# A change to a kernel

A Trainium2 kernel in raw Bass. Each change is traced through the code before it is run; then its result is given, and at the end why.

## The inputs

The reference program's inputs, by name, type and shape:

~~~text
L0_attn_x: float32 [4, 1024, 256]
L0_attn_w_attn: float32 [768, 256]
L0_attn_w_proj: float32 [256, 256]
L0_ffn_gate_w: float32 [8, 256]
L0_ffn_gate_b: float32 [8]
L0_ffn_expert_bias: float32 [8]
L0_ffn_w1: float32 [8, 256, 1024]
L0_ffn_b1: float32 [8, 1024]
L0_ffn_w2: float32 [8, 1024, 256]
L0_ffn_b2: float32 [8, 256]
~~~

## The kernel

This version passes the check below. Parts that the changes do not touch are left out, as marked.

~~~python
from contextlib import ExitStack
import concourse.bass as bass
from concourse import mybir
F32 = mybir.dt.float32
F16 = mybir.dt.float16
BF16 = mybir.dt.bfloat16
I32 = mybir.dt.int32
ALU = mybir.AluOpType
ACT = mybir.ActivationFunctionType
X_AX = mybir.AxisListType.X
AX_XY = mybir.AxisListType.XY
B, T, D = 4, 1024, 256
NT = B * T
NC = NT // 128
CPB = T // 128
H = 16
E = 8
F = 1024
NS = NT // 128 + E - 1
XSH = 10
R = 8
LAG = 12
NR = 8
NP = (NS + 4) // 5
NW = 8 * E
EXP = 255 << 23
C_ID, C_MASK, C_ME, C_MH, C_ONE, C_WT, C_SL, C_PK, C_T, C_N = (
    0, 128, 256, 258, 266, 274, 282, 282 + 5 * NP, 282 + 10 * NP, 283 + 10 * NP)
D_N = 72
D_P, D_SL, D_ID, D_N16 = (0, 1024, 1024 + 32 * NS, 1056 + 32 * NS)
RND = float(3 << 22)
class Count:
    def __init__(self, sem):
        self.sem, self.n = sem, 0
    def up(self):
        self.n += 1
        return self.sem
def on(c):
    return 0 <= c < NC
def n_inter(c):
    return c - c // CPB
def n_state(c):
    return c + 1 - (c + 1) // CPB
def program(nc, x, wall, wp, gb, eb, w1, b1, w2, b2, cst, cst2, cst3, tri, out):
    ctx = ExitStack()
    with ctx:
        def sb(name, shape, dt):
            return ctx.enter_context(nc.sbuf_tensor(name, shape, dt))
        def sem(name):
            return ctx.enter_context(nc.semaphore(name))
        PSS = {i: ctx.enter_context(nc.psum_tensor(f"ps{i}", [128, 1024 if i == 3 else 512], F32))
               for i in (0, 1, 2, 3, 5, 6, 7)}
        PS = [PSS[i][:, 0:512] if i != 4 else PSS[3][:, 512:1024] for i in range(8)]
        W = sb("W", [128, E * 8192], F16)
        ST = sb("ST", [128, 4096], F32)
        CT = sb("CT", [128, C_N], F32)
        XR = [sb(f"XR{i}", [128, 512], F32) for i in range(R)]
        xT = [sb(f"xT{i}", [128, 512], F16) for i in range(2)]
        WA = sb("WA", [128, 2, 2, 776], F16)
        AR = sb("AR", [128, 8960], F32)
        L = sb("L", [128, NC, E], F32)
        GBE = sb("GBE", [128, 2, E], F32)
# ... lines 63 to 67 left out
        DN = sb("DN", [128, 16], F32)
# ... lines 69 to 74 left out
        MX = sb("MX", [128, E, 2], F32)
        MM = sb("MM", [2, E], F32)
        MMD = sb("MMD", [2, E, 2], F32)
        BM = sb("BM", [128, E], F32)
        BMD = sb("BMD", [8, 9], F32)
        EM = sb("EM", [128, E, 2], F32)
        EB = sb("EB", [128, E], F32)
        EH = sb("EH", [128, E], I32)
        SC = sb("SC", [128, E, 2], I32)
        SB = sb("SB", [128, E], I32)
        TAs = sb("TAs", [128, E, 2], I32)
        ni = sb("ni", [128, 4], I32)
        SV = sb("SV", [128, 2], I32)
        def ar(a, n, dt=F32):
            v = AR[:, a:a + n]
            return v if dt == F32 else v.bitcast(dt)
        def cc(a, n, p=128):
            return CT[0:p, a:a + n]
        def sv(i):
            return SV[:, i:i + 1].bitcast(F32)
        QK = [ar(512 * i, 512) for i in range(2)]
        QM = [ar(2048 + 512 * i, 512).rearrange("p (g o n) -> p g o n", g=2, o=2) for i in range(2)]
        S32 = [ar(3072 + 512 * i, 512) for i in range(4)]
        KT32 = [ar(5120 + 256 * i, 256) for i in range(2)]
        YT1 = ar(5632, 512)
        Y32 = ar(6144, 256)
        YT2 = ar(6400, 256)
        XN = ar(6656, 256)
        V32 = [ar(6912 + 512 * i, 512).rearrange("p (h e) -> p h e", h=16) for i in range(2)]
        T32 = ar(7936, 512).rearrange("p (g h e) -> p g h e", g=2, h=8)
        WPF = ar(8448, 512).rearrange("p (k n) -> p k n", k=2)
        X16 = [t[:, 0:256].bitcast(F16) for t in XR]
        WF = ar(0, 1552).rearrange("p (k n) -> p k n", k=2)
        SQ = ar(1552, 776, BF16).rearrange("p (k n) -> p k n", k=2)
        ONF = ar(3200, 128)
        ON2 = ar(1888, 128)[0:2, :]
        TRI = ar(3328, 128)
        ID32 = cc(C_ID, 128)
        PSC = [PS[i] for i in (2, 3, 4, 7)]
        def psc(c, r):
            return PS[0] if c == NC - 1 and r == 0 else PSC[r]
        def py(c):
            return PS[3] if c == NC - 1 else PS[2]
        PMX = PS[1][0:2, 264:392]
        PMA = PS[1][:, 392:394]
        PBX = PS[7][0:8, 0:128]
        PBA = PS[7][:, 128:136]
        PX = PS[0][:, 256:512].bitcast(F16)
        msk = cc(C_MASK, 128).rearrange("p (o n) -> p o n", o=1).broadcast_to((128, 4, 128))
        mh = cc(C_MH, 8).rearrange("p (o h z) -> p o h z", o=1, z=1).broadcast_to((128, 2, 8, 17))
        par = cc(C_ME, 2).rearrange("p (g o n) -> p g o n", g=1, n=1).broadcast_to((128, 2, 2, 128))
        VA = ST[:, 0:2048]
        RT = ar(1024, 1024)
        RST = RT[:, 0:D_N]
        TT = RT[:, 72:144]
        TTC = TT.rearrange("p (e c) -> p e c", e=E)
        OX = RT[:, 144:180].bitcast(BF16)
        OXC = OX.rearrange("p (e c) -> p e c", e=E)
        OA = RT[:, 180:308].bitcast(BF16).rearrange("p (c e) -> p c e", e=E)
        R1, R2 = (RT[:, o:o + 64].rearrange("p (c e) -> p c e", e=E) for o in (308, 372))
        M1 = RT[:, 436:444]
        RO, KS, OB = (RT[:, 444 + 32 * i:476 + 32 * i] for i in range(3))
        PL, KT = (RT[:, 540 + 16 * i:556 + 16 * i].bitcast(F16) for i in range(2))
        NSF, CSF, NX, GBS = (RT[:, 572 + 8 * i:580 + 8 * i] for i in range(4))
        BAS = RT[:, 604:608].bitcast(BF16)
        C16 = VA[:, 0:D_N16 // 2].bitcast(F16)
        PLX = C16[:, D_P:D_P + 1024].rearrange("p (n c) -> p n c", c=8)
        SLX = C16[:, D_SL:D_SL + 32 * NS].rearrange("p (s c) -> p s c", c=32)
        IDX = C16[:, D_ID:D_ID + 32]
        EQS = VA[:, 1152:1776].bitcast(F16).rearrange("p (s c) -> p s c", c=32)
        RB8 = VA[:, 1776:1904].bitcast(BF16).rearrange("p (c e) -> p c e", e=E)
        PRK = PS[1][:, 400:472].rearrange("p (e c) -> p e c", e=E)
        WAF = WA[:, :, :, :].rearrange("p l k n -> p (l k n)")
        GE = WAF[:, 1248:1248 + 14 * 5 * NP].bitcast(F32).rearrange("p (s e) -> p s e", e=7)
        ESF, ESP = (WAF[:, o:o + 10 * NP].bitcast(F32) for o in (1810, 1890))
        IDZ, IDP = (WAF[:, o:o + 2 * NS].bitcast(F32) for o in (1970, 2050))
        PKF = WAF[:, 2130:2130 + 2 * NP].bitcast(F32)
        AO = [t[:, :].bitcast(F16).rearrange("p (n c) -> p n c", c=8) for t in XR[0:4]]
        wt = cc(C_WT, 8)
        NG = 6
        XG = [ar(o, 512) for o in (0, 512, 1024, 1536, 7168, 7680)]
        B2 = ar(2048, 2048)
        OUT = [ar(4096 + i * 256, 256) for i in range(3)]
        RB = [ar(4864 + i * 256, 256) for i in range(3)]
        es, ids = (ar(6656 + i * NS, NS, I32) for i in range(2))
        pk = ar(6656 + 2 * NS, NP, I32)
        XT16 = [ar(6144 + i * 256, 256, F16) for i in range(2)]
        H32 = [ST[:, i * 512:(i + 1) * 512] for i in range(2)]
        HH = [ST[:, 2048 + i * 256:2304 + i * 256].bitcast(F16) for i in range(4)]
        HL2 = [ST[:, 3072 + i * 256:3328 + i * 256].bitcast(F16) for i in range(4)]
        PT = PS[6][:, 0:256].bitcast(F16)
        scr = nc.dram_tensor("scr", [NT, 512], F32, kind="Internal").ap()
        outr = out.rearrange("b t d -> (b t) d")
        xr = x.rearrange("b t d -> (b t) d")
        def bc(ap, n):
            return ap.rearrange("p (c o) -> p c o", o=1).broadcast_to((128, ap.shape[1], n))
        def bm(ap, n):
            return ap.rearrange("p (o c) -> p o c", o=1).broadcast_to((128, n, ap.shape[1]))
        def quarter(n):
            return (w1, w2)[n % 8 // 4][n // 8][:, n % 4 * 512:n % 4 * 512 + 512]
        def staged(n, half):
            o = half * 2048 + n % 4 * 512
            return ST[:, o:o + 512]
        def weights(n):
            ex, i, q = n // 8, n % 8 // 4, n % 4
            src = staged(n, 1)
            if i == 0:
                o = ex * 8192 + q * 512
                return src, W[:, o:o + 512], W[:, o + 2048:o + 2560]
            o = ex * 8192 + 4096 + q * 1024
            w = W[:, o:o + 1024].rearrange("p (f l n) -> p f l n", f=2, l=2)
            return src.rearrange("p (f n) -> p f n", f=2), w[:, :, 0], w[:, :, 1]
        def eights(p, first):
            g = (p - first) // 8
            return g if (p - first) % 8 == 0 and 0 <= g < NC // 8 else None
        def new_quarters(p):
            def done(p):
                return max(0, min(2 * (p - 4) + 2 * max(p - NC, 0), NW))
            return range(done(p - 1), done(p))
        def experts(engine, tile, unit, s, n):
            n = min(n, NS - s)
            _, v = nc.values_load_multi_w_load_instructions(
                tile[0:1, s:s + n], engines=(engine,), min_val=0, max_val=(E - 1) * unit,
                skip_runtime_bounds_check_because="a slot's expert is a sum of E - 1 comparisons, each 0 or 1")
            return {s + i: v[i] for i in range(n)}
        d_x = [sem(f"d_x{i}") for i in range(R)]
        d_scr = [sem(f"d_scr{i}") for i in range(R)]
        d_wall = [sem(f"d_wall{k}") for k in range(2)]
        d_wp, d_cst, d_tri, d_small, d_cst2, d_b2 = (
            sem(n) for n in ("d_wp", "d_cst", "d_tri", "d_small", "d_cst2", "d_b2"))
        d_wm = [sem(f"d_wm{i}") for i in range(4)]
        d_ws = [sem(f"d_ws{i}") for i in range(4)]
        d_gat = [sem(f"d_gat{i}") for i in range(NG)]
        d_sca = [sem(f"d_sca{i}") for i in range(3)]
        p_ones, p_id, p_one16, p_tri, p_v32 = (sem(n) for n in ("p_ones", "p_id", "p_one16", "p_tri", "p_v32"))
        t_bmx, v_bmd, t_bma, v_eb1 = (sem(n) for n in ("t_bmx", "v_bmd", "t_bma", "v_eb1"))
        v_sq, a_sq, t_sq, v_sv, a_wa, v_wa, v_bm = (sem(n) for n in ("v_sq", "a_sq", "t_sq", "v_sv", "a_wa", "v_wa", "v_bm"))
        names = ("sums", "na", "nn", "nb", "xh", "xl", "xt", "xTc", "qk", "relu", "exp", "phi", "km", "sc", "pv", "ktr", "kt",
                 "vg", "vh", "lg", "in", "st", "t32", "y1", "yt1", "y", "yt2", "y2", "pr", "res")
        S = {n: sem(f"s_{n}") for n in names}
        s_ = [sem(f"s_s{i}") for i in range(4)]
        v_wmx, a_wsc, a_whi, p_wlo = (sem(n) for n in ("v_wmx", "a_wsc", "a_whi", "p_wlo"))
        v_mx, t_mx, v_mm, t_mxa, v_sc, v_ffn = (sem(n) for n in ("v_mx", "t_mx", "v_mm", "t_mxa", "v_sc", "v_ffn"))
        p_tt, p_carry, v_ro, p_pl = (sem(n) for n in ("p_tt", "p_carry", "v_ro", "p_pl"))
# ... lines 219 to 224 left out
        def sync(e):
            def load_x(c):
                if c >= R:
                    e.wait_ge(d_scr[c % R], 16 * (c // R))
                e.dma_start(XR[c % R][:, 256:512], xr[c * 128:(c + 1) * 128, :]).then_inc(d_x[c % R], 16)
            def load_max(n):
                if n >= 4:
                    e.wait_ge(v_wmx, n - 3)
                e.dma_start(staged(n, 0), quarter(n)).then_inc(d_wm[n % 4], 16)
            def load_split(n):
                if n >= 4:
                    e.wait_ge(p_wlo, n - 3)
                e.dma_start(staged(n, 1), quarter(n)).then_inc(d_ws[n % 4], 16)
            load_x(0)
            load_x(1)
            for k in range(2):
                e.dma_start(WF[:, k, :], wall[:, k, :]).then_inc(d_wall[k], 16)
            e.dma_start(CT[:, :], cst).then_inc(d_cst, 16)
            e.dma_start(TRI, tri).then_inc(d_tri, 16)
            e.dma_start(GBE[:, 0, :], gb).then_inc(d_small, 16)
            e.dma_start(GBE[:, 1, :], eb).then_inc(d_small, 16)
            e.dma_start(B1[:, :, :], b1).then_inc(d_small, 16)
            for n in range(4):
                load_max(n)
            for c in range(2, 4):
                load_x(c)
            e.dma_start(WPF, wp).then_inc(d_wp, 16)
            for c in range(4, R):
                load_x(c)
            for n in range(4):
                load_split(n)
            for p in range(NC + 5):
                c = p - 5
                if on(c):
                    e.wait_ge(S["res"], c + 1)
                    e.dma_start(scr[c * 128:(c + 1) * 128, :], XR[c % R][:, :]).then_inc(d_scr[c % R], 16)
                for n in (2 * p + 2, 2 * p + 3):
                    if 4 <= n < NW:
                        load_max(n)
                if p == 2:
                    e.wait_ge(v_wa, 2)
                    e.dma_start(RST, cst2).then_inc(d_cst2, 16)
                if p == NC:
                    e.wait_ge(v_wmx, NW)
                    e.dma_start(C16, cst3).then_inc(d_c16, 16)
                for n in new_quarters(p + 1):
                    if n >= 4:
                        load_split(n)
                if on(c) and c + R < NC:
                    load_x(c + R)
            e.dma_start(B2, b2).then_inc(d_b2, 16)
        def tensor(e):
            def warm(n):
                for _ in range(n):
                    e.matmul(PS[6][:, 384:512], one16[:, :], one16[:, :], start=True, stop=True)
            e.wait_ge(p_one16, 1)
            warm(64)
            for k in range(2):
# ... lines 283 to 286 left out
                for i in range(2):
                    a = e.matmul(PS[3 + i][:, 0:388], one16[:, :], SQ[:, k, i * 388:(i + 1) * 388],
                                 start=(k == 0), stop=(k == 1))
            a.then_inc(t_sq, 1)
            warm(36)
            def xt(c):
                e.wait_ge(S["xl"], c + 1)
                if c == 0:
                    e.wait_ge(p_id, 1)
                if c >= 1:
                    e.wait_ge(S["phi"], c)
                for i in range(4):
                    a = e.transpose(PX[:, i * 128:(i + 1) * 128], X16[c % R][:, i * 128:(i + 1) * 128], id16[:, :])
                a.then_inc(S["xt"], 1)
            def x_part(c, l, k):
                return xT[c % 2][:, l * 256 + k * 128:l * 256 + (k + 1) * 128]
# ... lines 303 to 333 left out
            def ktr(c):
                e.wait_ge(S["phi"], c + 1)
                for g in range(2):
                    a = e.transpose(PS[0][:, g * 128:(g + 1) * 128], QK[c % 2][:, 256 + g * 128:384 + g * 128], ID32)
                a.then_inc(S["ktr"], 1)
            def scores(c):
# ... lines 340 to 348 left out
                for g in range(2):
                    for r in range(4):
                        rows = slice(32 * r, 32 * r + 32)
                        a = e.matmul(psc(c, r)[:, g * 256:(g + 1) * 256], QK[c % 2][rows, 256 + g * 128:384 + g * 128],
                                     QM[c % 2][rows, g], start=True, stop=True)
                a.then_inc(S["sc"], 1)
            def inter(c):
                if c % CPB == 0:
                    return
                e.wait_ge(S["t32"], n_state(c - 1))
                e.wait_ge(S["y1"], c)
                for g in range(2):
                    for i in range(2):
                        j = 2 * g + i
                        a = e.matmul(PS[5][:, j * 128:(j + 1) * 128], T32[:, g, 4 * i:4 * i + 4, :],
                                     QK[c % 2][:, g * 128:(g + 1) * 128], start=(j == 0), stop=True,
                                     skip_group_check=True)
                a.then_inc(S["in"], 1)
            def pv(c):
# ... lines 368 to 370 left out
                for i in range(2):
                    e.wait_ge(s_[2 * i], c + 1)
                    e.wait_ge(s_[2 * i + 1], c + 1)
                    for g in range(2):
                        for t in range(2):
                            for o in range(2):
                                j, b = 2 * g + i, 2 * t + o
                                a = e.matmul(PS[5][32 * b:32 * b + 32, j * 128:(j + 1) * 128],
                                             V32[c % 2][:, 8 * g + 4 * i + b, :],
                                             S32[2 * i + t][:, (2 * g + o) * 128:(2 * g + o + 1) * 128],
                                             start=(c % CPB == 0 and j == 0), stop=True, skip_group_check=True)
                a.then_inc(S["pv"], 1)
            def st(c):
                if c % CPB == CPB - 1:
                    return
                e.wait_ge(S["kt"], c + 1)
                e.wait_ge(S["vh"], c + 1)
                if n_state(c) > 1:
                    e.wait_ge(S["t32"], n_state(c) - 1)
                for g in range(2):
                    a = e.matmul(PS[6][:, g * 136:(g + 1) * 136], KT32[c % 2][:, g * 128:(g + 1) * 128],
                                 V32[c % 2][:, 8 * g:8 * g + 8, 0:17], start=(c % CPB == 0 and g == 0),
                                 stop=True, skip_group_check=True)
                a.then_inc(S["st"], 1)
            def yt1(c):
                e.wait_ge(S["y1"], c + 1)
                if c == 0:
                    e.wait_ge(v_eb1, 1)
                if c == NC - 1:
                    e.wait_ge(s_[1], NC)
                else:
                    e.wait_ge(s_[0], min(c + 2, NC - 1))
                    if c >= 1:
                        e.wait_ge(S["res"], c)
                for j in range(4):
                    a = e.transpose(py(c)[:, j * 128:(j + 1) * 128], YT1[:, j * 128:(j + 1) * 128], ID32)
                a.then_inc(S["yt1"], 1)
            def yt2(c):
                e.wait_ge(S["y"], c + 1)
                for k in range(2):
                    a = e.transpose(py(c)[:, k * 128:(k + 1) * 128], Y32[:, k * 128:(k + 1) * 128], ID32)
                a.then_inc(S["yt2"], 1)
            def pr(c):
                e.wait_ge(S["y2"], c + 1)
                if c == 0:
                    e.wait_ge(d_wp, 16)
                for k in range(2):
                    a = e.matmul(py(c)[:, 256:512], YT2[:, k * 128:(k + 1) * 128], WPF[:, k, :],
                                 start=(k == 0), stop=(k == 1))
                a.then_inc(S["pr"], 1)
            def place(g):
                e.wait_ge(v_ox, g + 1)
                if g == 0:
                    e.wait_ge(p_tri, 1)
                n = min(8 * g + 12, NC)
                e.wait_ge(S["vh"], n)
                e.wait_ge(S["lg"], n)
                e.matmul(PRK, one16[:, :], OXC, start=True, stop=False)
                e.matmul(PRK[:, :, 0:8], tri16[:, :], OA[:, 8 * g:8 * g + 8, :].rearrange("p c e -> p e c"),
                         start=False, stop=True).then_inc(t_rk, 1)
            def mx(p):
                if p % 4 or not 1 <= p // 4 <= E:
                    return
                ex = p // 4 - 1
                e.wait_ge(v_mx, ex + 1)
                e.wait_ge(S["vh"], min(p - 1, NC))
                e.wait_ge(S["lg"], min(p - 1, NC))
                e.transpose(PMX, MX[:, ex, :], ID32).then_inc(t_mx, 1)
            def mxa(p):
                if p % 4 or not 1 <= p // 4 <= E:
                    return
                ex = p // 4 - 1
                e.wait_ge(v_mm, ex + 1)
                if ex == 0:
                    e.wait_ge(p_ones, 2)
                e.matmul(PMA, ON2, MMD[:, ex, :], start=True, stop=True).then_inc(t_mxa, 1)
            for p in range(NC + 1):
                if on(p - 3):
# ... lines 449 to 461 left out
                if p == 2:
                    e.wait_ge(v_bmd, 1)
                    e.wait_ge(p_ones, 1)
                    e.matmul(PBA, ONF[0:8, :], BMD[:, 0:8], start=True, stop=True).then_inc(t_bma, 1)
                if on(p - 4):
                    yt1(p - 4)
# ... lines 468 to 491 left out
            pr(NC - 3)
            e.wait_ge(S["t32"], n_state(NC - 2))
            warm(30)
            yt1(NC - 2)
# ... lines 496 to 511 left out
            def tx(s):
                e.wait_ge(d_gat[s % NG], 16 * (s // NG + 1))
                x16 = XG[s % NG][:, 0:256].bitcast(F16)
                for i in range(4):
                    a = e.transpose(PT[:, i * 128:(i + 1) * 128], x16[:, i * 128:(i + 1) * 128], id16[:, :])
                a.then_inc(t_tx, 1)
            at, packs = {}, []
            def expert(s):
                if s == 0:
                    _, v = nc.values_load_multi_w_load_instructions(
                        pk[0:1, :], engines=(mybir.EngineType.PE,), min_val=0, max_val=(1 << 15) - 1,
                        skip_runtime_bounds_check_because="five experts of three bits each")
                    packs.extend(v)
                at[s] = e.snap(packs[s // 5] & (7 << 3 * (s % 5)))
            def place_of(s):
                return at[s] * (8192 >> 3 * (s % 5))
# ... lines 528 to 544 left out
            def g2(s, f):
                h, fs = 2 * s + f // 4, slice(f % 4 * 128, f % 4 * 128 + 128)
                if f % 4 == 0:
                    e.wait_ge(v_hl, h + 1)
                off = 4096 + f * 512
                for src, w in ((HH, 512), (HL2, 256)):
                    a = e.matmul(PS[4 + s % 2][:, 0:w], src[h % 4][:, fs], W[:, off:off + 57344 + w][:, bass.ds(place_of(s), w)],
                                 start=(f == 0 and w == 512), stop=(f == 7), skip_group_check=True)
                if f == 3:
                    a.then_inc(t_hd, 1)
                if f == 7:
                    a.then_inc(t_g2, 1)
# ... lines 557 to 559 left out
            for t in range(8 * NS + LAG):
                s, f = t // 8, t % 8
                if s < NS:
                    g1(s, f)
                    if f == 2 and s + 1 < NS:
                        tx(s + 1)
                    if f == 4 and s + 1 < NS:
                        expert(s + 1)
                if t >= LAG:
                    g2((t - LAG) // 8, (t - LAG) % 8)
        def vector(e):
            def sums(c):
                e.wait_ge(d_x[c % R], 16 * (c // R + 1))
                if c >= 1:
                    e.wait_ge(S["na"], c)
                e.bn_stats(st6[:, :], XR[c % R][:, 256:512]).then_inc(S["sums"], 1)
            def na(c):
                e.wait_ge(S["sums"], c + 1)
                if c >= 4:
                    e.wait_ge(S["nn"], c // 2 - 1)
                e.bn_aggr(mv[:, c % 4, :], st6[:, :]).then_inc(S["na"], 1)
            def nb(c):
                e.wait_ge(S["nn"], c // 2 + 1)
                if c >= 1:
                    e.wait_ge(S["xl"], c)
                e.tensor_scalar(XN, XR[c % R][:, 256:512], mv[:, c % 4, 0:1],
                                rsn[:, c // 2 % 2, 0, c % 2:c % 2 + 1],
                                ALU.subtract, ALU.mult).then_inc(S["nb"], 1)
# ... lines 588 to 593 left out
            nb(0)
            e.wait_ge(t_sq, 1)
            e.tensor_reduce(nv[:, 0:1], PSS[3][:, :].rearrange("p (i n) -> p i n", i=2)[:, :, 0:388], AX_XY,
                            ALU.max).then_inc(dv.up(), 1)
# ... lines 598 to 602 left out
            e.wait_ge(dv.sem, dv.n)
            e.tensor_scalar(SV[:, 0:1], ni[:, 0:1], EXP, None, ALU.bitwise_and).then_inc(v_sv, 1)
            e.wait_ge(v_sv, 1)
            e.tensor_scalar(SV[:, 1:2], SV[:, 0:1], -1.0, 244.0 * 2 ** 23, ALU.mult, ALU.add).then_inc(v_sv, 1)
# ... lines 607 to 610 left out
            e.wait_ge(d_small, 48)
            e.tensor_reduce(BM[:, :], B1[:, :, :], X_AX, ALU.max, apply_absolute_value=True).then_inc(v_bm, 1)
            def largest_b1():
                e.wait_ge(t_bmx, 1)
                e.tensor_reduce(BMD[:, 8:9], PBX, X_AX, ALU.max).then_inc(dv.up(), 1)
                e.wait_ge(dv.sem, dv.n)
                e.tensor_scalar(BMD[:, 0:8], cc(C_ID, 8, 8), BMD[:, 8:9], None, ALU.mult).then_inc(v_bmd, 1)
            def exponent_b1():
                e.wait_ge(t_bma, 1)
                e.tensor_scalar(EB[:, :], PBA, 2.0 ** -47, 2.0 ** 113, ALU.max, ALU.min).then_inc(v_eb1, 1)
                e.wait_ge(v_eb1, 1)
                e.tensor_scalar(EB[:, :].bitcast(I32), EB[:, :].bitcast(I32), EXP, None,
                                ALU.bitwise_and).then_inc(dv.up(), 1)
                e.wait_ge(dv.sem, dv.n)
                e.tensor_scalar(EB[:, :].bitcast(I32), EB[:, :].bitcast(I32), float(1 << 23), None,
                                ALU.add).then_inc(dv.up(), 1)
                e.wait_ge(dv.sem, dv.n)
            def phi(c):
                e.wait_ge(S["exp"], c + 1)
                e.scalar_tensor_tensor(QK[c % 2], PS[0][:, :], 1.0, QK[c % 2], ALU.min, ALU.add).then_inc(S["phi"], 1)
            def s_mask(c, r):
                e.wait_ge(S["sc"], c + 1)
                if c >= 1:
                    e.wait_ge(S["pv"], c)
                e.tensor_tensor(S32[r].rearrange("p (b n) -> p b n", b=4),
                                psc(c, r)[:, :].rearrange("p (b n) -> p b n", b=4), msk, ALU.mult).then_inc(s_[r], 1)
            def t32(c):
                if c % CPB == CPB - 1:
                    return
                e.wait_ge(S["st"], n_state(c))
                if n_inter(c) > 0:
                    e.wait_ge(S["in"], n_inter(c))
                e.tensor_tensor(T32[:, :, :, 0:17], PS[6][:, 0:272].rearrange("p (g h e) -> p g h e", g=2, h=8),
                                mh, ALU.mult).then_inc(S["t32"], 1)
            def y(c):
                o = py(c)[:, :].rearrange("p (h e) -> p h e", h=16)
                d = DN[:, :].rearrange("p (h o) -> p h o", o=1)
                e.wait_ge(S["yt1"], c + 1)
                e.tensor_scalar(d, o[:, :, 16:17], 1e-6, None, ALU.add).then_inc(dv.up(), 1)
                e.wait_ge(dv.sem, dv.n)
                e.reciprocal(DN[:, :], DN[:, :]).then_inc(dv.up(), 1)
                e.wait_ge(dv.sem, dv.n)
                if c >= 1:
                    e.wait_ge(S["yt2"], c)
                e.tensor_tensor(Y32.rearrange("p (h e) -> p h e", h=16), o[:, :, 0:16],
                                d.broadcast_to((128, 16, 16)), ALU.mult).then_inc(S["y"], 1)
            def res(c):
                xb = XR[c % R]
                e.wait_ge(S["pr"], c + 1)
                e.tensor_tensor(xb[:, 256:512], py(c)[:, 256:512], xb[:, 256:512], ALU.add).then_inc(S["res"], 1)
            def w_max(n):
                if n >= NW:
                    return
                ex = n // 8
                e.wait_ge(d_wm[n % 4], 16 * (n // 4 + 1))
                e.tensor_reduce(MX8[:, n % 8 // 4, n % 4:n % 4 + 1], staged(n, 0), X_AX, ALU.max,
                                apply_absolute_value=True).then_inc(v_wmx, 1)
                if n % 8 == 7:
                    e.wait_ge(v_wmx, n + 1)
                    e.tensor_reduce(MX[:, ex, :], MX8[:, :, :], X_AX, ALU.max).then_inc(v_mx, 1)
            def largest(p):
                if p % 4 or not 1 <= p // 4 <= E:
                    return
                e.wait_ge(t_mx, p // 4)
                m = MM[:, p // 4 - 1:p // 4]
                e.tensor_reduce(m, PMX, X_AX, ALU.max).then_inc(dv.up(), 1)
                e.wait_ge(dv.sem, dv.n)
                e.tensor_scalar(MMD[:, p // 4 - 1, :], cc(C_ID, 2, 2), m, None, ALU.mult).then_inc(v_mm, 1)
            def scale(p):
                if p % 4 or not 1 <= p // 4 <= E:
                    return
                ex = p // 4 - 1
                m = PMA
                e.wait_ge(t_mxa, ex + 1)
                e.tensor_scalar(m, PMA, 2.0 ** -47, 2.0 ** 113, ALU.max, ALU.min).then_inc(v_sc, 1)
                e.wait_ge(v_sc, 3 * ex + 1)
                e.tensor_scalar(m.bitcast(I32), m.bitcast(I32), EXP, None, ALU.bitwise_and).then_inc(v_sc, 1)
                e.wait_ge(v_sc, 3 * ex + 2)
                e.tensor_scalar(SC[:, ex, :], m.bitcast(I32), -1.0, 268.0 * 2 ** 23,
                                ALU.mult, ALU.add).then_inc(v_sc, 1)
            def scales_ffn():
# ... lines 692 to 704 left out
                e.tensor_tensor(B1S[:, :].rearrange("p (x f) -> p x f", x=E), B1[:, :, :],
                                SB[:, :].bitcast(F32).rearrange("p (x o) -> p x o", o=1).broadcast_to((128, E, 8)),
                                ALU.mult).then_inc(v_ffn, 1)
            def pick_a(g):
                if g == 0:
                    e.wait_ge(d_cst2, 16)
                    e.tensor_tensor(GBS, GBE[:, 0, :], GBE[:, 1, :], ALU.add).then_inc(dv.up(), 1)
                    e.wait_ge(dv.sem, dv.n)
                e.wait_ge(S["lg"], 8 * g + 8)
                e.tensor_tensor(R1, L[:, 8 * g:8 * g + 8, :], bm(GBS, 8), ALU.add).then_inc(dv.up(), 1)
                e.wait_ge(dv.sem, dv.n)
                e.tensor_reduce(M1, R1, X_AX, ALU.max).then_inc(dv.up(), 1)
            def pick_b():
                e.wait_ge(dv.sem, dv.n)
                e.tensor_tensor(R1, R1, bc(M1, E), ALU.is_equal).then_inc(dv.up(), 1)
                e.wait_ge(dv.sem, dv.n)
                e.tensor_tensor(R1, R1, wt.rearrange("p (o e) -> p o e", o=1).broadcast_to((128, 8, E)),
                                ALU.mult).then_inc(dv.up(), 1)
            def pick_c(g):
                e.wait_ge(dv.sem, dv.n)
                e.tensor_reduce(M1, R1, X_AX, ALU.max).then_inc(dv.up(), 1)
                e.wait_ge(dv.sem, dv.n)
                e.tensor_tensor(OA[:, 8 * g:8 * g + 8, :], bc(M1, E),
                                wt.rearrange("p (o e) -> p o e", o=1).broadcast_to((128, 8, E)),
                                ALU.is_equal).then_inc(v_o16, 1)
            def ahead(g):
                if g < 3:
                    e.wait_ge(p_tt, g + 1)
                else:
                    e.wait_ge(v_o16, g + 1)
                    e.tensor_copy(TTC[:, :, 1:9],
                                  OA[:, 8 * g:8 * g + 8, :].rearrange("p c e -> p e c")).then_inc(dv.up(), 1)
                    e.wait_ge(dv.sem, dv.n)
                if g >= 1:
                    e.wait_ge(t_rk, g)
                    e.wait_ge(p_carry, g)
                e.tensor_tensor_scan(OX, RST, TT, 0.0, ALU.mult, ALU.add).then_inc(v_ox, 1)
            def bases():
                e.wait_ge(t_rk, 4)
                e.tensor_scalar(NX, PRK[:, :, 8], 63.5, 1.0 / 128, ALU.add, ALU.mult).then_inc(dv.up(), 1)
                e.wait_ge(dv.sem, dv.n)
                e.tensor_scalar(NSF, NX, RND, RND, ALU.add, ALU.subtract).then_inc(dv.up(), 1)
                e.wait_ge(dv.sem, dv.n)
                e.tensor_tensor_scan(CSF, cc(C_ONE, 8), NSF, 0.0, ALU.mult, ALU.add).then_inc(dv.up(), 1)
                e.wait_ge(dv.sem, dv.n)
                e.tensor_tensor(BAS, CSF, NSF, ALU.subtract).then_inc(dv.up(), 1)
                e.wait_ge(dv.sem, dv.n)
            def own(g):
                e.wait_ge(t_rk, g + 1)
                e.tensor_tensor(R2, PRK[:, :, 0:8].rearrange("p e c -> p c e"), OA[:, 8 * g:8 * g + 8, :],
                                ALU.mult).then_inc(v_own, 1)
            def own_sum(g):
                e.wait_ge(v_own, g + 1)
                e.tensor_reduce(RO[:, 8 * g:8 * g + 8], R2, X_AX, ALU.add).then_inc(v_ro, 1)
            def own_slot(g):
                ro, ks, ob = (t[:, 8 * g:8 * g + 8] for t in (RO, KS, OB))
                e.wait_ge(v_ro, g + 1)
                e.tensor_scalar(ob, ro, -63.5, 1.0 / 128, ALU.add, ALU.mult).then_inc(dv.up(), 1)
                e.wait_ge(dv.sem, dv.n)
                e.tensor_scalar(ks, ob, RND, RND, ALU.add, ALU.subtract).then_inc(dv.up(), 1)
                e.wait_ge(dv.sem, dv.n)
                e.scalar_tensor_tensor(PL[:, 8 * g:8 * g + 8], ks, -128.0, ro, ALU.mult, ALU.add).then_inc(dv.up(), 1)
# ... lines 767 to 780 left out
            def places(g):
                e.wait_ge(d_scr[g], 16 * (NC // R))
                e.wait_ge(d_c16, 16)
                if g < 3:
                    e.wait_ge(p_pl, g + 1)
                else:
                    e.wait_ge(dv.sem, dv.n)
                e.tensor_tensor(AO[g], PLX, bm(PL[:, 8 * g:8 * g + 8], 128), ALU.is_equal).then_inc(v_ao, 1)
            def first_slots():
                e.wait_ge(v_wmx, NW)
                e.tensor_tensor(RB8, OA, bm(BAS, NC), ALU.mult).then_inc(dv.up(), 1)
                e.wait_ge(dv.sem, dv.n)
                e.tensor_reduce(OB, RB8, X_AX, ALU.add).then_inc(dv.up(), 1)
                e.wait_ge(dv.sem, dv.n)
                e.wait_ge(p_pl, 3)
                e.tensor_tensor(KT, KS, OB, ALU.add).then_inc(dv.up(), 1)
            def to_slots():
                e.wait_ge(dv.sem, dv.n)
                e.tensor_tensor(EQS, SLX, bm(KT, NS), ALU.is_equal).then_inc(dv.up(), 1)
                e.wait_ge(dv.sem, dv.n)
                e.tensor_tensor(EQS, EQS, bm(IDX, NS), ALU.mult).then_inc(v_eq, 1)
# ... lines 802 to 864 left out
            res(NC - 1)
            e.tensor_tensor(GE, bc(cc(C_SL, 5 * NP), 7), bm(CSF[:, 0:7], 5 * NP), ALU.is_ge).then_inc(dv.up(), 1)
            e.wait_ge(dv.sem, dv.n)
            e.tensor_reduce(ESF, GE, X_AX, ALU.add).then_inc(dv.up(), 1)
# ... lines 869 to 874 left out
            e.scalar_tensor_tensor(ids[:, :], pid, 2048.0, IDP, ALU.add, ALU.subtract).then_inc(v_ids, 1)
            e.tensor_tensor(ESP, ESF, cc(C_PK, 5 * NP), ALU.mult).then_inc(dv.up(), 1)
            e.wait_ge(dv.sem, dv.n)
            e.tensor_reduce(PKF, ESP.rearrange("p (j i) -> p j i", i=5), X_AX, ALU.add).then_inc(dv.up(), 1)
# ... lines 879 to 883 left out
            def expert(s):
                if s % NR == 0:
                    at.update(experts(mybir.EngineType.DVE, es, 1, s, NR))
            def bias(s, q):
                h = 2 * s + q
                if h == 0:
                    e.wait_ge(v_ffn, 1)
                e.wait_ge(t_g1, h + 1)
                if h >= 2:
                    e.wait_ge(v_hl, h - 1)
                b = B1S[:, bass.ds(at[s] * 8 + 4 * q, 4)].rearrange("p (f o) -> p f o", o=1).broadcast_to((128, 4, 128))
                e.scalar_tensor_tensor(H32[h % 2].rearrange("p (f n) -> p f n", f=4),
                                       PS[h % 4][:, :].rearrange("p (f n) -> p f n", f=4),
                                       TAs[:, :, 0][:, bass.ds(at[s], 1)].bitcast(F32), b,
                                       ALU.mult, ALU.add).then_inc(v_h, 1)
            def low(h):
                e.wait_ge(a_hh, h + 1)
                if h >= 4:
                    if h % 2:
                        e.wait_ge(t_g2, h // 2 - 1)
                    else:
                        e.wait_ge(t_hd, h // 2 - 1)
                e.scalar_tensor_tensor(HL2[h % 4], H32[h % 2], 0.0, HH[h % 4], ALU.max, ALU.subtract).then_inc(v_hl, 1)
            def rest(s):
                if s == 0:
                    e.wait_ge(d_b2, 16)
                e.wait_ge(d_gat[s % NG], 16 * (s // NG + 1))
                if s >= 3:
                    e.wait_ge(v_out, s - 2)
                e.tensor_tensor(RB[s % 3], XG[s % NG][:, 256:512], B2[:, bass.ds(at[s] * 256, 256)],
                                ALU.add).then_inc(v_rb, 1)
            def add_up(s):
                ta = TAs[:, :, 1][:, bass.ds(at[s], 1)].bitcast(F32)
                e.wait_ge(t_g2, s + 1)
                e.wait_ge(v_rb, s + 1)
                if s >= 3:
                    e.wait_ge(d_sca[s % 3], 16 * (s // 3))
                e.scalar_tensor_tensor(OUT[s % 3], PS[4 + s % 2][:, 0:256], ta, RB[s % 3],
                                       ALU.mult, ALU.add).then_inc(dv.up(), 1)
                e.wait_ge(dv.sem, dv.n)
                e.scalar_tensor_tensor(OUT[s % 3], PS[4 + s % 2][:, 256:512], ta, OUT[s % 3],
                                       ALU.mult, ALU.add).then_inc(v_out, 1)
# ... lines 926 to 938 left out
        def scalar(e):
            e.wait_ge(d_wall[1], 16)
            e.activation(SQ[:, 1], WF[:, 1], ACT.Square).then_inc(a_sq, 1)
            def wa_hi(n):
                e.activation(WA[:, 0, :, n], WF[:, :, n], ACT.Copy, scale=sv(0)).then_inc(a_wa, 1)
            def xh(c):
                e.wait_ge(S["nb"], c + 1)
                e.activation(X16[c % R][:, 0:256], XN, ACT.Copy).then_inc(S["xh"], 1)
            def xTc(c):
                e.wait_ge(S["xt"], c + 1)
                if c >= 2:
                    e.wait_ge(S["vg"], c - 1)
                e.activation(xT[c % 2][:, :], PX, ACT.Copy).then_inc(S["xTc"], 1)
            def relu(c):
                e.wait_ge(S["qk"], c + 1)
                if c >= 2:
                    e.wait_ge(S["sc"], c - 1)
                if n_inter(c - 2) > 0:
                    e.wait_ge(S["in"], n_inter(c - 2))
                e.activation(QK[c % 2], PS[0][:, :], ACT.Relu, scale=sv(1)).then_inc(S["relu"], 1)
            def exp(c):
                e.wait_ge(S["relu"], c + 1)
                e.activation(PS[0][:, :], PS[0][:, :], ACT.Exp, scale=sv(1)).then_inc(S["exp"], 1)
            def kt(c):
                e.wait_ge(S["ktr"], c + 1)
                e.wait_ge(S["xt"], min(c + 2, NC))
                if n_state(c - 2) > 0:
                    e.wait_ge(S["st"], n_state(c - 2))
                e.activation(KT32[c % 2], PS[0][:, 0:256], ACT.Copy).then_inc(S["kt"], 1)
            def vh(c):
                e.wait_ge(S["vg"], c + 1)
                if c == 0:
                    e.wait_ge(p_v32, 1)
                if c >= 2:
                    e.wait_ge(S["pv"], c - 1)
                e.activation(V32[c % 2][:, :, 0:16], PS[1][:, 0:256].rearrange("p (h e) -> p h e", h=16), ACT.Copy,
                             scale=sv(1)).then_inc(S["vh"], 1)
            def lg(c):
                e.activation(L[:, c, :], PS[1][:, 256:264], ACT.Copy, scale=sv(1)).then_inc(S["lg"], 1)
            def y1(c):
                e.wait_ge(S["pv"], c + 1)
                if c >= 1:
                    e.wait_ge(S["yt1"], c)
                e.activation(YT1, PS[5][:, :], ACT.Copy).then_inc(S["y1"], 1)
            def y2(c):
                e.wait_ge(S["yt2"], c + 1)
                if c >= 1:
                    e.wait_ge(S["pr"], c)
                e.activation(YT2, py(c)[:, 0:256], ACT.Copy).then_inc(S["y2"], 1)
            def w_hi(n):
                if not 0 <= n < NW:
                    return
                src, hi_, _ = weights(n)
                e.wait_ge(a_wsc, n + 1)
                e.activation(hi_, src, ACT.Copy).then_inc(a_whi, 1)
            def w_scale(n):
                if not 0 <= n < NW:
                    return
                src = staged(n, 1)
                e.wait_ge(v_sc, 3 * (n // 8 + 1))
                e.wait_ge(d_ws[n % 4], 16 * (n // 4 + 1))
                e.activation(src, src, ACT.Copy,
                             scale=SC[:, n // 8, n % 8 // 4:n % 8 // 4 + 1].bitcast(F32)).then_inc(a_wsc, 1)
# ... lines 1002 to 1046 left out
            def tx(s):
                e.wait_ge(t_tx, s + 1)
                if s >= 2:
                    e.wait_ge(t_g1, 2 * (s - 2) + 2)
                e.activation(XT16[s % 2], PT, ACT.Copy).then_inc(a_tx, 1)
            def high(h):
                e.wait_ge(v_h, h + 1)
                if h >= 4:
                    if h % 2:
                        e.wait_ge(t_g2, h // 2 - 1)
                    else:
                        e.wait_ge(t_hd, h // 2 - 1)
                e.activation(HH[h % 4], H32[h % 2], ACT.Relu).then_inc(a_hh, 1)
# ... lines 1060 to 1065 left out
        def gpsimd(e):
            e.memset(one16[:, :], 1.0).then_inc(p_one16, 1)
            e.memset(ONF, 1.0).then_inc(p_ones, 1)
            def root(c, step):
                r_ = rsn[:, c // 2 % 2, :, :]
                m = 1.0 if step < 2 else float(2 ** XSH)
                e.wait_ge(po.sem, po.n)
                e.tensor_tensor(nr[:, :], r_[:, 0], r_[:, 0], ALU.mult).then_inc(po.up(), 1)
                e.wait_ge(po.sem, po.n)
                e.tensor_tensor(nr[:, :], nr[:, :], r_[:, 1], ALU.mult).then_inc(po.up(), 1)
                e.wait_ge(po.sem, po.n)
                e.tensor_scalar(nr[:, :], nr[:, :], -0.5 * m, 1.5 * m, ALU.mult, ALU.add).then_inc(po.up(), 1)
                e.wait_ge(po.sem, po.n)
                a = e.tensor_tensor(r_[:, 0], r_[:, 0], nr[:, :], ALU.mult)
                a.then_inc(po.up() if step < 2 else S["nn"], 1)
            def nn_begin(c):
                r_ = rsn[:, c // 2 % 2, :, :]
                e.wait_ge(S["na"], c + 1)
                if c >= 4:
                    e.wait_ge(S["nb"], c - 3)
                e.tensor_scalar(r_[:, 1], mv[:, c % 4 - 1:c % 4 + 1, 1], 1e-5, None, ALU.add).then_inc(po.up(), 1)
                e.wait_ge(po.sem, po.n)
                e.tensor_scalar(r_[:, 0].bitcast(I32), r_[:, 1].bitcast(I32), -0.5, float(0x5f3759df),
                                ALU.mult, ALU.add).then_inc(po.up(), 1)
                root(c, 0)
            def nn_end(c):
                root(c, 1)
                root(c, 2)
            def xl(c):
                e.wait_ge(S["xh"], c + 1)
                x16 = X16[c % R]
                e.tensor_tensor(x16[:, 256:512], XN, x16[:, 0:256], ALU.subtract).then_inc(S["xl"], 1)
            def km(c):
                e.wait_ge(S["phi"], c + 1)
                if c >= 2:
                    e.wait_ge(S["sc"], c - 1)
                q = QK[c % 2][:, 0:256].rearrange("p (g o n) -> p g o n", g=2, o=1).broadcast_to((128, 2, 2, 128))
                e.tensor_tensor(QM[c % 2], q, par, ALU.mult).then_inc(S["km"], 1)
            def counts(g):
                if g == 0:
                    e.wait_ge(d_cst2, 16)
                    e.memset(TTC[:, :, 0:1], 0.0)
                else:
                    e.wait_ge(v_ox, g)
                e.wait_ge(v_o16, g + 1)
                e.tensor_copy(TTC[:, :, 1:9], OA[:, 8 * g:8 * g + 8, :].rearrange("p c e -> p e c")).then_inc(p_tt, 1)
            def carry(g):
                e.wait_ge(v_ox, g + 1)
                e.tensor_copy(TTC[:, :, 0:1], OXC[:, :, 8:9]).then_inc(p_carry, 1)
            def own_slot(g):
                ro, ks, ob = (t[:, 8 * g:8 * g + 8] for t in (RO, KS, OB))
                e.wait_ge(v_ro, g + 1)
                e.tensor_scalar(ob, ro, -63.5, 1.0 / 128, ALU.add, ALU.mult).then_inc(po.up(), 1)
                e.wait_ge(po.sem, po.n)
                e.tensor_scalar(ks, ob, RND, RND, ALU.add, ALU.subtract).then_inc(po.up(), 1)
                e.wait_ge(po.sem, po.n)
                e.tensor_scalar(ob, ks, -128.0, None, ALU.mult).then_inc(po.up(), 1)
                e.wait_ge(po.sem, po.n)
                e.tensor_tensor(PL[:, 8 * g:8 * g + 8], ob, ro, ALU.add).then_inc(p_pl, 1)
            def w_lo(n):
                if not 0 <= n < NW:
                    return
                src, hi, lo_ = weights(n)
                e.wait_ge(a_whi, n + 1)
                e.tensor_tensor(lo_, src, hi, ALU.subtract).then_inc(p_wlo, 1)
            nn_begin(1)
            for p in range(NC + 5):
                if p == 0:
                    nn_end(1)
                    e.wait_ge(d_cst, 16)
                    e.tensor_copy(id16[:, :], cc(C_ID, 128)).then_inc(p_id, 1)
                if p == 1:
                    for v in V32:
                        e.memset(v[:, :, 16:17], 1.0)
                        e.memset(v[:, :, 17:32], 0.0)
                    e.memset(T32[:, :, :, :], 0.0).then_inc(p_v32, 1)
                    e.wait_ge(t_sq, 1)
                    e.memset(ON2, 1.0).then_inc(p_ones, 1)
                    e.wait_ge(d_tri, 16)
# ... lines 1145 to 1164 left out
                if eights(p, 14) in (0, 1, 2):
                    own_slot(eights(p, 14))
                if on(p + 2) and p % 2:
                    nn_begin(p + 2)
            e.wait_ge(a_xg0, 4)
# ... lines 1170 to 1172 left out
            def gather(s):
                if s == 2:
                    e.wait_ge(v_es, 1)
                    for i in (2, 3):
                        e.memset(XG[i], 0.0).then_inc(p_xg0, 1)
                    e.wait_ge(p_xg0, 2)
                if s >= NG:
                    e.wait_ge(v_rb, s - NG + 1)
                    e.wait_ge(t_tx, s - NG + 1)
                e.indirect_dma_start(XG[s % NG], None, scr, bass.IndirectOffsetOnAxis(ids[:, s:s + 1], 0),
                                     bounds_check=NT - 1, oob_is_err=False).then_inc(d_gat[s % NG], 16)
            def scatter(s):
                e.wait_ge(v_out, s + 1)
                e.indirect_dma_start(outr, bass.IndirectOffsetOnAxis(ids[:, s:s + 1], 0), OUT[s % 3], None,
                                     bounds_check=NT - 1, oob_is_err=False).then_inc(d_sca[s % 3], 16)
            for s in range(NG):
# ... lines 1189 to 1203 left out
def kernel(**inputs):
    import numpy as np
    import concourse.bacc as _bacc
    from concourse import mybir as _mybir
    from concourse.bass_utils import run_bass_kernel_spmd as _run
    p = "L0_ffn_"
    x = np.ascontiguousarray(inputs["L0_attn_x"])
    wall = np.concatenate([inputs["L0_attn_w_attn"], inputs[p + "gate_w"]], 0)
    wall = np.ascontiguousarray(wall.T.reshape(2, 128, 776).transpose(1, 0, 2))
    wp = np.ascontiguousarray(np.asarray(inputs["L0_attn_w_proj"]).T.reshape(2, 128, 256).transpose(1, 0, 2))
    gb = np.ascontiguousarray(np.broadcast_to(np.asarray(inputs[p + "gate_b"])[None], (128, E)))
    eb = np.ascontiguousarray(np.broadcast_to(np.asarray(inputs[p + "expert_bias"])[None], (128, E)))
    w1 = np.ascontiguousarray(np.asarray(inputs[p + "w1"]).reshape(E, 2, 128, F).transpose(0, 2, 1, 3)
                              .reshape(E, 128, 2048))
    w2 = np.ascontiguousarray(np.asarray(inputs[p + "w2"]).reshape(E, 8, 128, D).transpose(0, 2, 1, 3)
                              .reshape(E, 128, 2048))
    b1 = np.ascontiguousarray(np.asarray(inputs[p + "b1"]).reshape(E, 8, 128).transpose(2, 0, 1))
    b2 = np.ascontiguousarray(np.broadcast_to(np.asarray(inputs[p + "b2"]).reshape(1, E * D), (128, E * D)))
    i = np.arange(128)
    cst = np.zeros((128, C_N), np.float32)
    cst[:, C_ID:C_ID + 128] = np.eye(128)
    cst[:, C_MASK:C_MASK + 128] = i[None, :] >= i[:, None]
    cst[:, C_ME:C_ME + 2] = (i[:, None] // 16 % 2) == np.arange(2)[None]
    cst[:, C_MH:C_MH + 8] = (i[:, None] // 16) == np.arange(8)[None]
    cst[:, C_ONE:C_ONE + 8] = 1.0
    cst[:, C_WT:C_WT + 8] = 8 - np.arange(8)[None]
    cst[:, C_SL:C_SL + 5 * NP] = np.arange(5 * NP)[None]
    cst[:, C_PK:C_PK + 5 * NP] = (8 ** (np.arange(5 * NP) % 5))[None]
    cst2 = np.ascontiguousarray(np.broadcast_to((np.arange(72) % 9 != 0).astype(np.float32)[None], (128, D_N)))
    cst3 = np.zeros((128, D_N16), np.float16)
    cst3[:, D_P:D_P + 1024] = (np.arange(1024) // 8)[None]
    cst3[:, D_SL:D_SL + 32 * NS] = (np.arange(32 * NS) // 32)[None]
    t = np.arange(32)[None] * 128 + i[:, None]
    cst3[:, D_ID:D_ID + 32] = np.where(t < 2048, t - 2048, t - 2047)
    tri = (i[:, None] < i[None, :]).astype(np.float32)
    cst[:, C_T] = i
    nc = _bacc.Bacc("TRN2", target_bir_lowering=False, num_devices=1)
    arrays, args = {}, []
    for name, a in (("x", x), ("wall", wall), ("wp", wp), ("gb", gb), ("eb", eb), ("w1", w1), ("b1", b1),
                    ("w2", w2), ("b2", b2), ("cst", cst), ("cst2", cst2), ("cst3", cst3), ("tri", tri)):
        arrays[f"in_{name}"] = a
        args.append(nc.dram_tensor(f"in_{name}", a.shape, _mybir.dt.from_np(a.dtype), kind="ExternalInput").ap())
    args.append(nc.dram_tensor("out_0", (B, T, D), _mybir.dt.float32, kind="ExternalOutput").ap())
    program(nc, *args)
    r = _run(nc, [arrays], core_ids=[0])
    return r.results[0]["out_0"]
~~~

## The check

Each version is built for the chip and then run in the instruction-level simulator with its race detector on. The run must end, and the outputs must be finite and agree with the reference within bounds. A version can fail by a data race, a semaphore race, a deadlock, NaN or inf, wrong values, a read of memory that it has not written, or a refusal by the build. The simulator fills memory that was never written with NaN and refuses most reads of bytes that still belong to an earlier tile.

## Change 1, to the kernel above

~~~diff
--- before.py
+++ after.py
@@ -41,7 +41,7 @@
     return c - c // CPB
 def n_state(c):
     return c + 1 - (c + 1) // CPB
-def program(nc, x, wall, wp, gb, eb, w1, b1, w2, b2, cst, cst2, cst3, tri, out):
+def program(nc, x, wall, wp, gb, eb, w1, b1, w2, b2, cst, cst2, cst3, tri, cmh, out):
     ctx = ExitStack()
     with ctx:
         def sb(name, shape, dt):
@@ -121,7 +121,8 @@
         PBA = PS[7][:, 128:136]
         PX = PS[0][:, 256:512].bitcast(F16)
         msk = cc(C_MASK, 128).rearrange("p (o n) -> p o n", o=1).broadcast_to((128, 4, 128))
-        mh = cc(C_MH, 8).rearrange("p (o h z) -> p o h z", o=1, z=1).broadcast_to((128, 2, 8, 17))
+        MH = ar(1632, 136)
+        mh = MH.rearrange("p (b t e) -> p b t e", b=4, t=2)
         par = cc(C_ME, 2).rearrange("p (g o n) -> p g o n", g=1, n=1).broadcast_to((128, 2, 2, 128))
         VA = ST[:, 0:2048]
         RT = ar(1024, 1024)
@@ -200,6 +201,7 @@
         d_x = [sem(f"d_x{i}") for i in range(R)]
         d_scr = [sem(f"d_scr{i}") for i in range(R)]
         d_wall = [sem(f"d_wall{k}") for k in range(2)]
+        d_mh = sem("d_mh")
         d_wp, d_cst, d_tri, d_small, d_cst2, d_b2 = (
             sem(n) for n in ("d_wp", "d_cst", "d_tri", "d_small", "d_cst2", "d_b2"))
         d_wm = [sem(f"d_wm{i}") for i in range(4)]
@@ -241,6 +243,7 @@
                 e.dma_start(WF[:, k, :], wall[:, k, :]).then_inc(d_wall[k], 16)
             e.dma_start(CT[:, :], cst).then_inc(d_cst, 16)
             e.dma_start(TRI, tri).then_inc(d_tri, 16)
+            e.dma_start(MH, cmh).then_inc(d_mh, 16)
             e.dma_start(GBE[:, 0, :], gb).then_inc(d_small, 16)
             e.dma_start(GBE[:, 1, :], eb).then_inc(d_small, 16)
             e.dma_start(B1[:, :, :], b1).then_inc(d_small, 16)
@@ -388,9 +391,12 @@
                 if n_state(c) > 1:
                     e.wait_ge(S["t32"], n_state(c) - 1)
                 for g in range(2):
-                    a = e.matmul(PS[6][:, g * 136:(g + 1) * 136], KT32[c % 2][:, g * 128:(g + 1) * 128],
-                                 V32[c % 2][:, 8 * g:8 * g + 8, 0:17], start=(c % CPB == 0 and g == 0),
-                                 stop=True, skip_group_check=True)
+                    for b in range(4):
+                        h = 8 * g + 2 * b
+                        a = e.matmul(PS[6][32 * b:32 * b + 32, g * 34:(g + 1) * 34],
+                                     KT32[c % 2][:, g * 128 + 32 * b:g * 128 + 32 * b + 32],
+                                     V32[c % 2][:, h:h + 2, 0:17], start=(c % CPB == 0 and g == 0),
+                                     stop=True, skip_group_check=True)
                 a.then_inc(S["st"], 1)
             def yt1(c):
                 e.wait_ge(S["y1"], c + 1)
@@ -640,8 +646,13 @@
                 e.wait_ge(S["st"], n_state(c))
                 if n_inter(c) > 0:
                     e.wait_ge(S["in"], n_inter(c))
-                e.tensor_tensor(T32[:, :, :, 0:17], PS[6][:, 0:272].rearrange("p (g h e) -> p g h e", g=2, h=8),
-                                mh, ALU.mult).then_inc(S["t32"], 1)
+                if c == 0:
+                    e.wait_ge(d_mh, 16)
+                for g in range(2):
+                    a = e.tensor_tensor(T32[:, g, :, 0:17].rearrange("p (b t) e -> p b t e", b=4),
+                                        PS[6][:, g * 34:(g + 1) * 34].rearrange("p (o t e) -> p o t e", o=1, t=2)
+                                        .broadcast_to((128, 4, 2, 17)), mh, ALU.mult)
+                a.then_inc(S["t32"], 1)
             def y(c):
                 o = py(c)[:, :].rearrange("p (h e) -> p h e", h=16)
                 d = DN[:, :].rearrange("p (h o) -> p h o", o=1)
@@ -1237,10 +1248,11 @@
     cst3[:, D_ID:D_ID + 32] = np.where(t < 2048, t - 2048, t - 2047)
     tri = (i[:, None] < i[None, :]).astype(np.float32)
     cst[:, C_T] = i
+    cmh = ((i[:, None] // 16) == np.arange(136)[None] // 17).astype(np.float32)
     nc = _bacc.Bacc("TRN2", target_bir_lowering=False, num_devices=1)
     arrays, args = {}, []
     for name, a in (("x", x), ("wall", wall), ("wp", wp), ("gb", gb), ("eb", eb), ("w1", w1), ("b1", b1),
-                    ("w2", w2), ("b2", b2), ("cst", cst), ("cst2", cst2), ("cst3", cst3), ("tri", tri)):
+                    ("w2", w2), ("b2", b2), ("cst", cst), ("cst2", cst2), ("cst3", cst3), ("tri", tri), ("cmh", cmh)):
         arrays[f"in_{name}"] = a
         args.append(nc.dram_tensor(f"in_{name}", a.shape, _mybir.dt.from_np(a.dtype), kind="ExternalInput").ap())
     args.append(nc.dram_tensor("out_0", (B, T, D), _mybir.dt.float32, kind="ExternalOutput").ap())
~~~

### Trace

1. The hunks, in order.
- `program` gains a parameter `cmh` between `tri` and `out`.
- `mh` stops being a broadcast of `CT` columns. It becomes a view of the new `MH = ar(1632, 136)`, which is AR float columns 1632..1767.
- New semaphore `d_mh`.
- `sync` issues `e.dma_start(MH, cmh).then_inc(d_mh, 16)` after the TRI load.
- `st(c)`: 2 matmuls of 136 columns into PS[6] become 8 matmuls of 32 partitions by 34 columns.
- `t32(c)`: one DVE op becomes two (one per g), reading PS[6] columns 0..67, with a `d_mh` wait at c = 0.
- `kernel`: builds `cmh` as [128, 136] fp32 and adds it to the inputs.

2. Parameter order. The array loop ends with `("tri", tri), ("cmh", cmh)`, then `out_0` is appended. `program(nc, *args)` therefore binds cmh and out correctly. `cmh` is `.astype(np.float32)`, shape (128, 136), the same as MH's [128, 136] fp32. This matches.

3. The mask's values. `np.arange(136)[None] // 17` gives the head 0..7 for column 17h+e. The entry is 1 where `i // 16` equals h. With `"p (b t e) -> p b t e", b=4, t=2`, index (b, t, e) is column 34b+17t+e, so h = 2b+t. At partition 40, i // 16 = 2, so the ones sit at b=1, t=0. The old mask had the same meaning over h.

4. `st` by hand at c=0, g=0, b=1. h = 2. lhsT is KT32[0] columns 32..63, giving 32 output rows at partitions 32..63. rhs is `V32[0][:, 2:4, 0:17]`, 34 columns. The output is PS[6][32:64, 0:34], so shapes agree. At g=1, b=3: h = 14, KT32 columns 224..255, V32 heads 14 and 15, output PS[6][96:128, 34:68]. Only blocks where the row's head lies in its own pair are computed, and those are the ones the mask can keep.

5. Do the starts disturb accumulation? `start=(c % CPB == 0 and g == 0)` holds for four matmuls, b = 0..3, each in its own 32-partition quadrant. On the Trainium skill's PSUM page, a first matmul clears the written bits of the whole bank but only on the quadrants it writes. Start b=1 therefore leaves quadrant 0 alone. Each g=1 matmul then finds cleared bits at columns 34..67 and overwrites. At c=1 (or c=9) nothing starts and all eight add. At c=8 the four starts reset the state for the next sequence. Different column tiles may write one bank at once, and K is 128 rows in all of them, so there is a single row tile. The accumulation is sound.

6. `t32` operands. Input 0 is PS[6][:, 34g:34g+34] as [128, 1, 2, 17], broadcast to [128, 4, 2, 17]. Input 1 is `mh`, [128, 4, 2, 17] in SBUF. The output is `T32[:, g, :, 0:17]`, split to [128, 4, 2, 17]. There is one PSUM input and three free dims. For partition p the value at (b, t, e) is PS[6][p, 34g+17t+e] times [p//16 == 2b+t]. Kept entries have p in quadrant b, where that column holds head 8g+2b+t. The results equal the old ones.

7. The missing increment on the first DVE op. Only the g=1 op carries `S["t32"]`. Its readers are `inter` and the next `st`. DVE is a strict FIFO on the skill's ScalarE/VectorE queue note, and g=0 and g=1 touch disjoint T32 columns, so neither reads the other's result. The count stays one per call, so `n_state` waits are unchanged. No fault shows here.

8. Who else owns AR 1632..1767 late in the kernel? RT is ar(1024, 1024), but its named views end at `BAS = RT[:, 604:608]`, which is AR column 1631. MH starts right after it. QK covers 0..1023 and QM starts at 2048. WF is ar(0, 1552) and ends at 1551. XG[3] = ar(1536, 512) is cleared in `gather(2)` behind `v_es`, in the slot phase; the last t32 is c = NC-2. The lines around `v_es` are left out in part.

9. Who owns those columns early? `SQ = ar(1552, 776, BF16)`. Is this 776 bf16 elements or 776 float columns? `ar` slices `AR[:, a:a + n]` first and bitcasts afterwards, so it takes 776 float columns, 1552..2327, giving 1552 bf16 elements. The rearrange with k = 2 gives 776 elements each. SQ[:, 0] is float columns 1552..1939 and SQ[:, 1] is 1940..2327. MH at 1632..1767 lies wholly inside SQ[:, 0], at bf16 elements 160..431 of it.

10. Is the MH load held until SQ is dead? In `sync`, the sequence is load_x(0), load_x(1), two WF loads, CT, TRI, then `e.dma_start(MH, cmh)`. No `wait_ge` stands before it: load_x(0) and load_x(1) have c < R, so they wait for nothing. By contrast, RST in the same region is loaded behind `e.wait_ge(v_wa, 2)`. MH has no such wait.

11. Do SQ's users wait for the MH load? The tensor engine reads `SQ[:, k, i * 388:(i + 1) * 388]` in the sums of squares. For k=0, i=0 this is elements 0..387, and for i=1 elements 388..775. The elements 160..431 that MH covers are hit by both. The waits before these matmuls are partly left out (lines 283 to 286), but `d_mh` is a new semaphore and the diff adds just one wait on it: `if c == 0: e.wait_ge(d_mh, 16)` in DVE's `t32(0)`. t32(0) comes after state matmuls that need `sv(1)`, which itself comes after `t_sq`. So nothing orders the matmul read of SQ[:, 0] against the MH write.

12. Could queue order order them indirectly? WF[:, 0] was issued earlier on the same queue, and TRI too, but the skill's DMA page says two DMAs through one queue are not ordered in completion, and waiting on d_wall says nothing of d_mh. The write of SQ[:, 0] (its producer is in left-out lines; the scalar one writes only SQ[:, 1]) likewise cannot wait for `d_mh`. Both the write and the read of those bytes are concurrent with the DMA.

13. Consequences by schedule. If the DMA lands after the squares and before the matmul, mask floats are summed as squares. If it lands before the squares, the squares stay in MH and T32 is multiplied by garbage. Even the favourable order, after the matmuls, is enforced by nothing. With the detector on, the unordered pair is itself the first failure, well before any output comparison.

14. Weighing. The state blocks, the mask layout, the starts and the operand shapes all close. The fault is the unguarded MH load onto SQ[:, 0], unordered on every schedule with the accesses to SQ. Wrong values would follow but rank second. The expected report is a data race in SBUF at AR columns 1632..1767.

Verdict before the run: it fails with a data race (chance of passing: 3 in 100).

### Result

The version failed with a data race.

~~~text
RaceCondition: Single-core race (core 0)
WRITE(AR) without proper synchronization with prior op WRITE(AR) that updates d_mh to 16, but this WRITE only waited on d_mh >= 0. The prior op is SDMA packets on HWDGE queue of SP (qSPDynamicHW) engines 0,1,2,3,4,5,6,7,8,9,10,11,12,13,14,15 (#6 on engine 0).
Prior Instruction I-22448 :  SP DMACopy out=[dt.float32@AR_set+1632:[[8960, 128], [1, 136]]] in=[dt.float32@in_cmh_set:[[136, 128], [1, 136]]] queue=qSPDynamicHW mode=Copy oob_is_err=True cce_op=AluOpType.bypass single_packet=False ant_dge_precooked=True  update:S[d_mh]+=16
Current Instruction I-16152 : DVE TensorTensor wait:S[d_wall0]>=16 out=[dt.bfloat16@AR_set+3104:[[17920, 128], [1, 776]]] in=[dt.float32@AR_set:[[8960, 128], [1, 776]], dt.float32@AR_set:[[8960, 128], [1, 776]]] op=AluOpType.mult  update:S[v_sq]++1
~~~

## Trying a fix

Steps 9 to 11 already found it. I-22448 is the MH load at AR+1632, adding 16 to `d_mh`; I-16152 is DVE's square into bf16 3104, float column 1552, `SQ[:, 0]`, waiting only on `d_wall0`. The load needs `t_sq`, raised after the matmuls have read SQ.

~~~diff
--- before.py
+++ after.py
@@ -244,5 +244,4 @@
             e.dma_start(CT[:, :], cst).then_inc(d_cst, 16)
             e.dma_start(TRI, tri).then_inc(d_tri, 16)
-            e.dma_start(MH, cmh).then_inc(d_mh, 16)
             e.dma_start(GBE[:, 0, :], gb).then_inc(d_small, 16)
             e.dma_start(GBE[:, 1, :], eb).then_inc(d_small, 16)
@@ -257,4 +256,6 @@
             for n in range(4):
                 load_split(n)
+            e.wait_ge(t_sq, 1)
+            e.dma_start(MH, cmh).then_inc(d_mh, 16)
             for p in range(NC + 5):
                 c = p - 5
~~~

The last sum-of-squares matmul raises `t_sq`, so the load follows every read of SQ and, through the likely waits on `v_sq` and `a_sq`, both squares. The first loads are queued before the new wait, so a deadlock is unlikely. `ON2` starts at column 1888, clear of MH, and `XG[3]` is cleared only after `v_es`. The remaining risk is a left-out user of columns 1632 to 1767, or a fault in the state blocks that the race hid. Chance of passing: 86 in 100.

The patched version passed the check.

The run confirms that a load issued behind `e.wait_ge(t_sq, 1)` passes; the patched version was not run on a chip. The patch cures the fault by order and keeps all of the change. With it, `sync` holds the mask and its main loop until the square sums end. That both squares precede `t_sq` was a guess at left-out lines, marked likely; the pass agrees with it.

## Why change 1 failed

The Trainium skill's DMA page decides it: only the full completion count shows that data has landed, and sharing a queue does not order the completion of DMAs, so the square's wait on `d_wall0` says nothing of the mask load. Before the change the mask lay in `CT`, a tensor of its own, so no mask load touched SQ. A run on a chip could go wrong: squares landing last destroy the mask, and a mask landing between the squares and the matmuls corrupts the sums. Neither outcome was run as values.

The trace in hindsight. The forecast of a data race was right, and steps 9 and 10 decided it.

One side statement is false. Step 7 says of the `S["t32"]` op "Its readers are `inter` and the next `st`"; the tensor code also has `e.wait_ge(S["t32"], n_state(NC - 2))` before `warm(30)`. Nothing turned on it.

Step 11 rested on left-out waits, and step 12 on an unseen producer, which the message supplies. The reported pair is write against write, while step 11 led with the matmul read. Step 13's wrong values are the same race, which the patched version removes.

To carry over. When a new constant is loaded by DMA into a reused scratch area, work out every overlapping view in the same units, taking slices and bitcasts in the order of the code, and check that the load is ordered after the last use of the old contents, write or read; a wait only at the new data's reader does not protect the earlier owner.
